# A change to a kernel

A Trainium2 kernel in raw Bass. Each change is traced through the code before it is run; then its result is given, and at the end why.

## The inputs

From the reference program:

~~~python
kernel_name = 'mk_xattn_seq_d2_seqx_r8_f318a0'
~~~

The reference program's inputs, by name, type and shape:

~~~text
x: float32 [64, 64, 128]
ctx_1024: float32 [64, 64, 128]
mask_BxS2_ik0: int32 [64, 64]
L0_xattn_w_qkv: float32 [128, 384]
L0_xattn_b_qkv: float32 [384]
L0_xattn_w_ckv: float32 [128, 256]
L0_xattn_b_ckv: float32 [256]
L0_xattn_g1: float32 [128]
L0_xattn_be1: float32 [128]
L0_xattn_g2: float32 [128]
L0_xattn_be2: float32 [128]
L0_xattn_gf: float32 [128]
L0_xattn_bf: float32 [128]
L0_xattn_w1: float32 [128, 512]
L0_xattn_b1: float32 [512]
L0_xattn_w2: float32 [512, 128]
L0_xattn_b2: float32 [128]
L1_xattn_ln_w: float32 [128]
L1_xattn_ln_b: float32 [128]
L1_xattn_wq: float32 [128, 128]
L1_xattn_bq: float32 [128]
L1_xattn_wk: float32 [128, 128]
L1_xattn_bk: float32 [128]
L1_xattn_wv: float32 [128, 128]
L1_xattn_bv: float32 [128]
L1_xattn_wo: float32 [128, 128]
L1_xattn_bo: float32 [128]
~~~

## The kernel

This version passes the check below. Parts that the changes do not touch are left out, as marked.

~~~python
from collections import namedtuple
from contextlib import ExitStack
import concourse.bass as bass
from concourse import mybir
ALU = mybir.AluOpType
ACT = mybir.ActivationFunctionType
AX_X = mybir.AxisListType.X
F32 = mybir.dt.float32
F16 = mybir.dt.float16
BF16 = mybir.dt.bfloat16
I32 = mybir.dt.int32
P = 128
B, T, D = 64, 64, 128
H, DH, F = 16, 8, 512
CB = 8
CHUNKS = B // CB
TOK = CB * T
TILES = TOK // P
FC = F // P
G = 4
HG = H // G
PARTS = 2
TERMS = 3
# ... lines 24 to 26 left out
PAIRS = H // 2
VW = 16
TOPS = 32
# ... lines 30 to 32 left out
N_VEC = 12 + FC
KEYMASK = 32768.0
FILL = 16 * TERMS * G
Body = namedtuple("Body", "reg base")
FIRST, LAST = -1, CHUNKS
SLOTS = 12
STARTS = ((FIRST, 8), (0, 8), (LAST, 4))
LAG = {"in": -1, "ffn": 0, "out": 1}
def after(i, n=1):
    return Body(i.reg, i.base + n)
def chunk(stage, i):
    return i.base - LAG[stage] + (0 if i.reg is None else i.reg)
def odd(stage, i):
    return (i.base - LAG[stage]) % 2
def runs(stage, i):
    return i.reg is not None or 0 <= i.base - LAG[stage] < CHUNKS
def unit_stage(t):
    return "ffn" if t < 5 else "out" if t < 9 else "in"
# ... lines 51 to 54 left out
def ahead(i, t, n):
    for _ in range(n):
        i, t = (after(i), 0) if t == SLOTS - 1 else (i, t + 1)
# ... lines 58 to 84 stand in the diff
POOLED = [("keep", "ffn"), ("mask_row", "ffn"), ("gain", "ffn"), ("offset", "ffn"), ("x1_b2", "ffn"),
          ("x2_bo", "ffn")]
SIDES = []
for _t in range(SLOTS):
    if _t in NAT:
# ... lines 90 to 102 stand in the diff
        whole = sum(happens(n, s, a) for a in range(FIRST, b) for n, s in events if who in (None, READER.get(n)))
        part = [e for e in events[:names.index(name) + 1] if who in (None, READER.get(e[0]))]
        return whole + sum(happens(n, s, b) for n, s in part if b >= FIRST)
    n = upto(i.base)
    if i.reg is None:
        return n
    period = len([e for e in events if who in (None, READER.get(e[0]))])
    assert n > 0 and upto(i.base + 1) - n == period
    return i.reg * period + n
def some(count):
    return not isinstance(count, int) or count > 0
# ... lines 114 to 121 left out
C_IDB, C_EQ, C_HK, C_HQ = 0, P, 2 * P, 2 * P + T
# ... lines 123 to 144 left out
def xattn_program(nc, io, consts, out):
    ctx = ExitStack()
    with ctx:
        def sb(name, shape, dt=F32):
            return ctx.enter_context(nc.sbuf_tensor(name, shape, dt))
        def two(name, shape, dt=F32):
            return [sb(f"{name}{n}", shape, dt) for n in (0, 1)]
        def sem(name):
            return ctx.enter_context(nc.semaphore(name))
# ... lines 154 to 156 left out
        w2 = sb("w2", [P, FC, D])
        w_t = sb("w_t", [P, 4, D])
        vectors = sb("vectors", [N_VEC, P])
        cols = sb("cols", [P, N_VEC])
        (G1, BE1, GF, BF, LW, LB, BQ0, BK0, BKC, BQ1, BK1, BV1) = range(12)
# ... lines 162 to 173 left out
        identity_b = cstb[:, C_IDB:C_IDB + P]
# ... lines 175 to 179 left out
        normed_t = sb("normed_t", [P, TOK])
        normed_f = sb("normed_f", [P, TILES, D])
        normed_ft = sb("normed_ft", [P, TOK])
        ctx_t = two("ctx_t", [P, TOK])
        q_part = sb("q_part", [P, PARTS, TOK], F16)
        q_diag = sb("q_diag", [P, PARTS, CB, HG, T], F16)
        k_part = sb("k_part", [P, PARTS, CB, 2, T], F16)
        k1_part = sb("k1_part", [P, PARTS, TOK], F16)
        q_stack = two("q_stack", [P, G, CB, HG * T], F16)
        k_stack = two("k_stack", [P, G, CB, 2 * T], F16)
        q1_stack = sb("q1_stack", [P, G, CB, HG * T], F16)
        k1_stack = sb("k1_stack", [P, G, TOK], F16)
# ... lines 192 to 199 stand in the diff
        var_eps = {n: sb(f"var_eps_{n}", [P, TILES]) for n, _ in NORMS}
        rstd = {n: sb(f"rstd_{n}", [P, TILES]) for n, _ in NORMS}
        o_t = sb("o_t", [P, 4, 2, T])
        rden = sb("rden", [P, 32])
        o_nat = sb("o_nat", [P, 2, D])
        x1 = two("x1", [P, TILES, D])
        x2 = two("x2", [P, TILES, D])
        hidden = sb("hidden", [P, FC, TOK])
        k1_full = sb("k1_full", [P, TOK])
        mix_t = sb("mix_t", [P, TOK])
        mask_in = sb("mask_in", [P, TOK], I32)
        keep = sb("keep", [P, TOK])
        mask_row = two("mask_row", [P, TOK], F16)
        result = sb("result", [P, TILES, D])
        w_nat = k1_full
# ... lines 215 to 221 stand in the diff
        s_cols_read = sem("s_cols_read")
        s_wt = sem("s_wt")
        s_wt_read = sem("s_wt_read")
        s_setup = sem("s_setup")
        s_cast = sem("s_cast")
        s_x = sem("s_x")
        s_ctx = sem("s_ctx")
        s_mask = sem("s_mask")
        s_taken = sem("s_taken")
        s_var = sem("s_var")
        s_rstd = sem("s_rstd")
        s_norm = sem("s_norm")
        s_job = sem("s_job")
        s_act_job = sem("s_act_job")
        s_dve_job = sem("s_dve_job")
        s_hi = sem("s_hi")
        s_diag = sem("s_diag")
        s_k1_lo = sem("s_k1_lo")
        s_kst = sem("s_kst")
        s_qst = sem("s_qst")
        s_k1st = sem("s_k1st")
        s_q1st = sem("s_q1st")
# ... lines 244 to 249 stand in the diff
        s_o_t = sem("s_o_t")
        s_side = sem("s_side")
        s_side_read = sem("s_side_read")
        s_x1 = sem("s_x1")
        s_stored = sem("s_stored")
        s_step = sem("s_step")
        tokens = lambda a: a.rearrange("(c t b) q d -> c (b q) t d", c=CHUNKS, b=2)
# ... lines 257 to 288 left out
        def _(sp):
            def fill(stack, part, order, filled, terms=range(TERMS)):
                for t in terms:
                    for g in range(G):
                        rows = slice(HG * DH * g, HG * DH * (g + 1))
                        sp.dma_start(stack[HG * DH * t:HG * DH * (t + 1), g], part[rows, order[t]]).then_inc(filled, 16)
            def body(i):
                diag = q_diag[:].rearrange("p a b h q -> p a b (h q)")
                if runs("in", i):
                    c = chunk("in", i)
                    n_before = nth(RESIDUALS, after(i, -1), 5)
                    if some(n_before):
                        sp.wait_ge(s_x1, n_before)
                    sp.dma_start(x_in[odd("in", i)][:], x_d[c]).then_inc(s_x, 16)
                    if i.base != FIRST:
                        sp.wait_ge(s_act_job, nth(JOBS, after(i, -1), "ctx_t", "act"))
                    sp.dma_start(ctx_in[:], ctx_d[c]).then_inc(s_ctx, 16)
                if i.base == FIRST:
                    for dst, src in first_loads:
                        sp.dma_start(dst, src).then_inc(s_const, 16)
                if runs("ffn", i):
                    n_before = nth(POOLED, after(i, -1), "mask_row")
                    if some(n_before):
# ... lines 312 to 318 stand in the diff
                if runs("in", i):
                    sp.wait_ge(s_dve_job, nth(JOBS, i, "k0", "dve"))
                    fill(k_stack[odd("in", i)], k_part[:].rearrange("p a b s k -> p a b (s k)"), K_PART, s_kst)
                    sp.wait_ge(s_diag, nth(DIAGS, i, "q0_hi"))
                    fill(q_stack[odd("in", i)], diag, Q_PART, s_qst, (0, 1))
                    sp.wait_ge(s_diag, nth(DIAGS, i, "q0"))
                    fill(q_stack[odd("in", i)], diag, Q_PART, s_qst, (2,))
                if runs("ffn", i):
                    sp.wait_ge(s_k1_lo, chunk("ffn", i) + 1)
                    fill(k1_stack, k1_part, K_PART, s_k1st)
                    sp.dma_start(k1_stack[ROWS:ROWS + 1], mask_row[odd("ffn", i)][ROWS:ROWS + 1].unsqueeze(1).broadcast_to(
                        [1, G, TOK])).then_inc(s_k1st, 16)
                if runs("out", i):
                    sp.wait_ge(s_dve_job, nth(JOBS, i, "out", "dve"))
                    sp.dma_start(out_d[chunk("out", i)], result[:]).then_inc(s_stored, 16)
            pipeline(sp, body)
            sp.wait_ge(s_stored, 16 * (CHUNKS + 1))
# ... lines 336 to 342 stand in the diff
            def set_up():
                nc.gpsimd.memset(keep[:], 0.0).then_inc(s_stored, 16)
# ... lines 345 to 353 left out
            def body(i):
                if i.base == FIRST:
                    for dst, src in late_loads:
                        nc.gpsimd.dma_start(dst, src).then_inc(s_late, 16)
# ... lines 358 to 364 stand in the diff
                    pool.wait_ge(s_late, N_LATE)
                if runs("ffn", i):
                    o = odd("ffn", i)
                    nc.gpsimd.tensor_scalar(keep[:], mask_in[:], 0, 0, ALU.is_equal, ALU.is_equal).then_inc(s_pool, 1)
                    nc.gpsimd.tensor_scalar(mask_row[o][:], mask_in[:], 0, -KEYMASK, ALU.is_equal,
                                            ALU.mult).then_inc(s_pool, 1)
                    root(i, "x1")
                    pool.wait_ge(s_norm, nth(NORMS, i, "x1"))
                    nc.gpsimd.tensor_tensor(normed_f[:], normed_f[:], rows(row_g2), ALU.mult).then_inc(s_pool, 1)
                    pool.wait_ge(s_pool, nth(POOLED, i, "gain"))
                    nc.gpsimd.tensor_tensor(normed_f[:], normed_f[:], rows(row_be2), ALU.add).then_inc(s_pool, 1)
                    root(i, "x1_again")
                    nc.gpsimd.tensor_tensor(x1[o][:], x1[o][:], rows(row_b2), ALU.add).then_inc(s_pool, 1)
                    root(i, "x2")
# ... lines 379 to 385 stand in the diff
                act.wait_ge(s_job, nth(JOBS, i, name))
                return dense_bank[BANK[name]]
            def exp(i, t):
                act.wait_ge(s_scores_k, nth(UNITS, i, t))
                for n in (0, 1):
                    ins = nc.scalar.activation(
# ... lines 392 to 397 stand in the diff
                    act.wait_ge(s_side, nth(SIDES, i, ("nat", t)))
                half_of = (t + 1) % 2
                if layer(t) == 0:
                    dst = o_t[:, :, half_of, :].rearrange("p (s a) q -> p a s q", s=2)
                    src = mixed[:, 0:256].rearrange("p (a s q) -> p a s q", a=2, s=2)
                else:
                    dst = o_t[:, :, half_of, :]
                    src = mixed[:, 0:256].rearrange("p (g q) -> p g q", g=G)
                nc.scalar.copy(dst, src).then_inc(s_o_t, 1)
# ... lines 407 to 413 stand in the diff
                    side[:, 0:2 * P].rearrange("p (s t q) -> p s t q", s=2, t=2), ACT.Identity,
                    bias=cols[:, BV1:BV1 + 1]).then_inc(s_side_read, 1)
            def high(i, name, dst, src, bias):
                nc.scalar.activation(dst, src, ACT.Identity, bias=cols[:, bias:bias + 1]).then_inc(s_hi, 1)
            def keys(name, i):
                return job(i, name)[:].rearrange("p (b k) -> p b k", k=T)
            def scaled(i, name, dst, gain, offset):
# ... lines 421 to 470 stand in the diff
                        mix(i, t)
                    dense(i, t, "a")
                    dense(i, t, "b")
                    if unit:
                        copy_mixed(i, t)
                    if (i.base, t) == (FIRST, 11):
                        act.wait_ge(s_wt, 1)
                        nc.scalar.copy(w_t[:].rearrange("p w n -> p (w n)"), dense_bank[1][:]).then_inc(s_wt_read, 1)
            act.wait_ge(s_cols, 1)
            nc.scalar.copy(cols[:], query_bank[1][:, 0:N_VEC]).then_inc(s_cols_read, 1)
            act.wait_ge(s_cols_read, 1)
            act.wait_ge(s_setup, N_FILLS)
            pipeline(act, body)
        @block.tensor
        def _(pe):
# ... lines 486 to 489 left out
            def open_job(i, name):
                before, other = job_before(i, name)
                if before.base >= FIRST:
                    who = READER[other]
                    pe.wait_ge(s_act_job if who == "act" else s_dve_job, nth(JOBS, before, other, who))
                return dense_bank[BANK[name]]
            def transposes(i, name, src):
# ... lines 497 to 499 left out
                ins.then_inc(s_job, 1)
            def product(i, name, w, src):
                b = open_job(i, name)
                nc.tensor.matmul(b[:], w, src[:], start=True, stop=True).then_inc(s_job, 1)
            def by_tokens(i, name, src_t, w):
                b = open_job(i, name)
                for n in range(TILES):
                    ins = nc.tensor.matmul(b[:, n * D:(n + 1) * D], src_t[:, n * P:(n + 1) * P], w, start=True,
                                           stop=True)
# ... lines 509 to 541 stand in the diff
                if (t, where) == (8, "b") and runs("ffn", i):
# ... lines 543 to 566 stand in the diff
                    pe.wait_ge(s_kst if t == 9 else s_k1st, (FILL if t == 9 else FILL + 16) * (c + 1))
                    pe.wait_ge(s_qst if t == 9 else s_q1st, FILL * (c + 1))
                for n in (0, 1):
                    n_before = 2 * (nth(UNITS, i, t) - 1) - 1 + n
                    if some(n_before):
                        pe.wait_ge(s_taken, n_before)
                    if layer(t) == 0:
                        nc.tensor.matmul(
                            query_bank[n][:].rearrange("p (a k) -> p a k", a=4)[:, :, 0:T], eye_query,
                            hide_key.unsqueeze(1).broadcast_to([P, 4, T]), start=True, stop=False,
                            skip_group_check=True)
                        for a in range(4):
                            g, half_of = 2 * n + a // 2, a % 2
                            ins = nc.tensor.matmul(
                                query_bank[n][:, a * P:(a + 1) * P],
                                q_stack[o][0:ROWS, g, b, P * half_of:P * half_of + P],
                                k_stack[o][0:ROWS, g, b, :], start=False, stop=(a == 3),
                                skip_group_check=True)
                    else:
                        s = 2 * b + n
                        for a in range(PAIRS):
                            ins = nc.tensor.matmul(
                                query_bank[n][:, a * T:(a + 1) * T],
                                q1_stack[:, a // 2, s, P * (a % 2):P * (a % 2) + P],
                                k1_stack[:, a // 2, s * T:(s + 1) * T], start=(a == 0), stop=(a == PAIRS - 1),
                                skip_group_check=True)
                    ins.then_inc(s_scores_q, 1)
            def by_key(i, t):
                b, o = place(t), odd(unit_stage(t), i)
                for n in (0, 1):
                    for m in (0, 1):
# ... lines 598 to 601 left out
                        else:
                            for s in (0, 1):
                                at = 2 * b + s
                                nc.tensor.matmul(
# ... lines 606 to 625 stand in the diff
                if some(n_before):
                    pe.wait_ge(s_side_read, n_before)
                for n in range(4):
                    ins = nc.tensor.transpose(side[:, n * P:(n + 1) * P], o_t[:, n].rearrange("p b q -> p (b q)"),
                                              identity)
                ins.then_inc(s_side, 1)
            def to_features(i, t):
                n_before = nth(SIDES, i, ("back", t)) - 1
                if some(n_before):
                    pe.wait_ge(s_side_read, n_before)
                for s in (0, 1):
                    ins = nc.tensor.transpose(side[:, s * P:(s + 1) * P], o_nat[:, s, :], identity)
                ins.then_inc(s_side, 1)
            def values(i, t):
                pe.wait_ge(s_probs, nth(UNITS, i, t))
                n_before = nth(UNITS, i, t) - 1
                if some(n_before):
                    pe.wait_ge(s_o_t, n_before)
# ... lines 644 to 651 left out
                else:
                    for h in range(H):
                        j, g = h % 4, h // 4
                        ins = nc.tensor.matmul(
                            mixed[32 * j:32 * j + 32, T * g:T * g + T],
                            v1[:, b, h].rearrange("p s w -> p (s w)"), pr[:, h, :], start=True, stop=True)
                ins.then_inc(s_mixed, 1)
            def body(i):
                for t in range(SLOTS):
                    unit = runs(unit_stage(t), i)
                    if (i.base, t) == (FIRST, 8):
                        pe.wait_ge(s_cast, 4)
                        pe.wait_ge(s_setup, N_FILLS)
# ... lines 665 to 670 stand in the diff
                        to_tokens(i, t)
# ... lines 672 to 685 stand in the diff
                                                      identity)
                        ins.then_inc(s_wt, 1)
# ... lines 688 to 690 left out
        def _(dve):
            steps = [0]
            def step(ins):
                steps[0] += 1
                ins.then_inc(s_step, 1)
                dve.wait_ge(s_step, steps[0])
            def set_up():
                dve.wait_ge(s_const, N_CONST)
                dve.wait_ge(s_late, N_LATE)
                dve.wait_ge(s_setup, N_FILLS)
# ... lines 701 to 704 left out
            def job(i, name):
                dve.wait_ge(s_job, nth(JOBS, i, name))
                return dense_bank[BANK[name]]
            def flat(a):
                return a[:].rearrange("p t d -> p (t d)")
            def norm_stats(i, name, src):
# ... lines 711 to 716 left out
                nc.vector.tensor_scalar(var_eps[name][:], mean_var[name][:, :, 1], EPS, None,
                                        ALU.add).then_inc(s_var, 1)
# ... lines 719 to 724 left out
            def low(i, name, src, bias, hi, lo):
                dve.wait_ge(s_hi, nth(HIGHS, i, name))
                nc.vector.scalar_tensor_tensor(out=lo, in0=src, scalar=cols[:, bias:bias + 1], in1=hi, op0=ALU.add,
                                               op1=ALU.subtract).then_inc(s_dve_job, 1)
            def diagonal(a):
                for s in range(HG):
                    ins = nc.vector.tensor_scalar(
                        q_diag[:, a, :, s, :], q_part[:, a, :].rearrange("p (b q) -> p b q", q=T),
                        hh_mask[:, s:s + 1], None, ALU.mult)
                ins.then_inc(s_diag, 1)
# ... lines 735 to 741 stand in the diff
                    nc.vector.tensor_reduce(maxima[:, w * n:w * n + w],
# ... lines 743 to 754 stand in the diff
                    o, tile = odd(NAT[t], i), place(t - 1) // 2
                    nat = side[:].rearrange("p (s e) -> p s e", s=2)
                    for s in (0, 1):
                        ins = nc.vector.reciprocal(rden[:, 8 * s:8 * s + 8], nat[:, s, VW * s + DH:256:32])
                    step(ins)
                    for s in (0, 1):
                        num = nat[:, s].rearrange("p (a w) -> p a w", w=32)[:, :, VW * s:VW * s + DH]
                        ins = nc.vector.tensor_tensor(
                            o_nat[:, 0, :].rearrange("p (a s d) -> p a s d", s=2, d=DH)[:, :, s, :], num,
                            rden[:, 8 * s:8 * s + 8].unsqueeze(2).broadcast_to([P, PAIRS, DH]), ALU.mult)
                    ins.then_inc(s_side_read, 1)
                    dve.wait_ge(s_side_read, nth(SIDES, i, ("nat", t)))
                    nc.vector.tensor_tensor(x1[o][:, tile, :], x_in[o][:, tile, :], o_nat[:, 0, :],
                                            ALU.add).then_inc(s_x1, 1)
                else:
                    nat = side[:].rearrange("p (h s w) -> p h s w", h=H, s=2)
                    both = rden[:].rearrange("p (h s) -> p h s", s=2)
                    step(nc.vector.reciprocal(both, nat[:, :, :, DH]))
                    for s in (0, 1):
                        ins = nc.vector.tensor_tensor(
# ... lines 775 to 813 stand in the diff
                        ALU.add).then_inc(s_dve_job, 1)
                if (t, where) == (5, "a") and runs("ffn", i):
                    dve.wait_ge(s_x1, nth(RESIDUALS, i, 5))
# ... lines 817 to 852 stand in the diff
                    unit = runs(unit_stage(t), i) or (i.base, t) in STARTS
                    if (i.base, t) == (FIRST, 8):
# ... lines 855 to 869 stand in the diff
        "L0_xattn_g1", "L0_xattn_be1", "L0_xattn_g2", "L0_xattn_be2", "L0_xattn_gf", "L0_xattn_bf", "L0_xattn_w1",
        "L0_xattn_b1", "L0_xattn_w2", "L0_xattn_b2", "L1_xattn_ln_w", "L1_xattn_ln_b", "L1_xattn_wq", "L1_xattn_bq",
# ... lines 872 to 887 left out
~~~

## The check

Each version is built for the chip and then run in the instruction-level simulator with its race detector on. The run must end, and the outputs must be finite and agree with the reference within bounds. A version can fail by a data race, a semaphore race, a deadlock, NaN or inf, wrong values, a read of memory that it has not written, or a refusal by the build. The simulator fills memory that was never written with NaN and refuses most reads of bytes that still belong to an earlier tile.

## Change 1, to the kernel above

~~~diff
--- before.py
+++ after.py
@@ -58,27 +58,24 @@
         if not runs(unit_stage(t), i):
             return None
     return i, t
-def behind(i, t):
-    return (i, t - 1) if t else (after(i, -1), SLOTS - 1)
 JOB_LIST = [
-    ("q1", 0, "a", "out", 1, "dve"),
-    ("ctx_t", 1, "a", "in", 0, "act"), ("k_ctx", 1, "b", "in", 0, "dve"),
-    ("x_t", 2, "a", "in", 0, "act"), ("k0", 2, "b", "in", 0, "dve"),
-    ("q0", 3, "a", "in", 0, "dve"),
-    ("v0a", 4, "a", "in", 0, "dve"), ("v0b", 5, "a", "in", 0, "dve"),
-    ("f_t", 7, "b", "ffn", 1, "act"),
+    ("ctx_t", 0, "b", "in", 0, "act"), ("k_ctx", 1, "a", "in", 0, "dve"),
+    ("x_t", 1, "b", "in", 0, "act"), ("k0", 2, "a", "in", 0, "dve"),
+    ("q0", 2, "b", "in", 0, "dve"),
+    ("v0a", 3, "a", "in", 0, "dve"), ("v0b", 4, "a", "in", 0, "dve"),
+    ("k1", 6, "a", "ffn", 1, "dve"), ("f_t", 7, "b", "ffn", 1, "act"),
     ("w1_0", 8, "b", "ffn", 0, "act"), ("w1_1", 8, "b", "ffn", 1, "act"),
     ("w1_2", 8, "b", "ffn", 0, "act"), ("w1_3", 8, "b", "ffn", 1, "act"),
-    ("w2", 9, "b", "ffn", 0, "dve"), ("k1", 10, "a", "ffn", 1, "dve"),
-    ("v1", 10, "b", "ffn", 0, "act"), ("x2_t", 11, "b", "ffn", 1, "act"),
-    ("out", 11, "c", "out", 1, "dve")]
+    ("v1", 9, "a", "ffn", 0, "act"), ("w2", 9, "b", "ffn", 1, "dve"),
+    ("out", 11, "a", "out", 0, "dve"), ("x2_t", 11, "a", "ffn", 1, "act"),
+    ("q1", 11, "b", "ffn", 1, "dve")]
 JOBS = [(name, stage) for name, _, _, stage, _, _ in JOB_LIST]
 BANK = {name: bank for name, _, _, _, bank, _ in JOB_LIST}
 READER = {name: who for name, _, _, _, _, who in JOB_LIST}
 UNITS = [(t, unit_stage(t)) for t in range(SLOTS)]
 NORMS = [("x", "in"), ("x1", "ffn"), ("x1_again", "ffn"), ("x2", "ffn")]
-HIGHS = [("q1", "out"), ("k_ctx", "in"), ("k0", "in"), ("q0", "in"), ("k1", "ffn")]
-DIAGS = [("q1_hi", "out"), ("q1", "out"), ("q0_hi", "in"), ("q0", "in")]
+HIGHS = [("k_ctx", "in"), ("k0", "in"), ("q0", "in"), ("k1", "ffn"), ("q1", "ffn")]
+DIAGS = [("q1", "out"), ("q0_hi", "in"), ("q0", "in"), ("q1_hi", "ffn")]
 NAT = {1: "ffn", 3: "ffn", 5: "ffn", 7: "out", 9: "out", 11: "in"}
 BACK = (8, 10)
 RESIDUALS = [(t, NAT[t]) for t in (1, 3, 5, 11)]
@@ -90,13 +87,8 @@
         SIDES.append((("nat", _t), NAT[_t]))
     if _t in BACK:
         SIDES.append((("back", _t), "out"))
-    SIDES.append((("top", _t), "top"))
 def happens(name, stage, b):
-    i = Body(None, b)
-    if stage == "top":
-        t = name[1]
-        return (runs(unit_stage(t), i) or (b, t) in STARTS) and ahead(i, t, 1) is not None
-    return runs(stage, i)
+    return runs(stage, Body(None, b))
 def nth(events, i, name, who=None):
     names = [e[0] for e in events]
     def upto(b):
@@ -192,8 +184,8 @@
         v0 = two("v0", [P, CB, H, VW])
         v1 = sb("v1", [P, TILES, H, 2, VW])
         probs = two("probs", [P, H, T])
-        top = sb("top", [P, 2, PAIRS])
-        top_rep = two("top_rep", [P, TOPS], BF16)
+        top = two("top", [P, 2, PAIRS])
+        top_rep = [sb(f"top_rep{n}", [P, TOPS], BF16) for n in range(3)]
         top_row = two("top_row", [P, P], BF16)
         stat6 = sb("stat6", [P, TILES, 6])
         mean_var = {n: sb(f"mean_var_{n}", [P, TILES, 2]) for n, _ in NORMS}
@@ -215,7 +207,7 @@
         spread_in = hidden
         bank = [ctx.enter_context(nc.psum_tensor(f"bank{n}", [P, 512], F32)) for n in range(8)]
         query_bank, key_bank, dense_bank, side, mixed = bank[0:2], bank[2:4], bank[4:6], bank[6], bank[7]
-        side_rows = side[0:TOPS, 0:P // 2].bitcast(BF16)
+        turned = mixed[0:TOPS, 256:256 + P // 2].bitcast(BF16)
         s_const = sem("s_const")
         s_late = sem("s_late")
         s_cols = sem("s_cols")
@@ -244,6 +236,8 @@
         s_pool = sem("s_pool")
         s_scores_q = sem("s_scores_q")
         s_top = sem("s_top")
+        s_turned = sem("s_turned")
+        s_row = sem("s_row")
         s_scores_k = sem("s_scores_k")
         s_probs = sem("s_probs")
         s_mixed = sem("s_mixed")
@@ -312,7 +306,7 @@
                         sp.wait_ge(s_pool, n_before)
                     sp.dma_start(mask_in[:], mask_d[chunk("ffn", i)].partition_broadcast(P)).then_inc(s_mask, 16)
                 if runs("out", i):
-                    sp.wait_ge(s_diag, nth(DIAGS, i, "q1_hi"))
+                    sp.wait_ge(s_diag, nth(DIAGS, after(i, -1), "q1_hi"))
                     fill(q1_stack, diag, Q_PART, s_q1st, (0, 1))
                     sp.wait_ge(s_diag, nth(DIAGS, i, "q1"))
                     fill(q1_stack, diag, Q_PART, s_q1st, (2,))
@@ -336,7 +330,7 @@
         @block.gpsimd
         def _(pool):
             fills = [(half[:], -0.5), (v0[0][:], 0.0), (v0[1][:], 0.0), (top_row[0][:], 0.0), (top_row[1][:], 0.0),
-                     (top_rep[0][:], 0.0), (top_rep[1][:], 0.0)]
+                     (top_rep[0][:], 0.0), (top_rep[1][:], 0.0), (top_rep[2][:], 0.0)]
             fills += [(v0[n][:, :, :, DH:DH + 1], 1.0) for n in (0, 1)]
             fills += [(v1[:], 0.0), (v1[0:T, :, :, 0, DH:DH + 1], 1.0), (v1[T:P, :, :, 1, DH:DH + 1], 1.0),
                       (k1_stack[ROWS:P], 0.0), (q1_stack[ROWS:P], 0.0), (q1_stack[ROWS:ROWS + 1], KEYMASK)]
@@ -358,7 +352,7 @@
                     set_up()
                 if runs("ffn", i):
                     pool.wait_ge(s_mask, 16 * (chunk("ffn", i) + 1))
-                    pool.wait_ge(s_dve_job, nth(JOBS, after(i, -1), "out", "dve"))
+                    pool.wait_ge(s_dve_job, nth(JOBS, after(i, -1), "q1", "dve"))
                 if runs("in", i):
                     root(i, "x")
                 if i.base == 0:
@@ -379,7 +373,7 @@
                     pool.wait_ge(s_norm, nth(NORMS, i, "x2"))
                     nc.gpsimd.tensor_tensor(x2[o][:], x2[o][:], rows(row_bo), ALU.add).then_inc(s_pool, 1)
             pipeline(pool, body)
-        N_FILLS = 15
+        N_FILLS = 16
         @block.scalar
         def _(act):
             def job(i, name):
@@ -392,6 +386,9 @@
                         probs[t % 2][:, 8 * n:8 * n + 8].rearrange("p h q -> p (h q)"), key_bank[n][:],
                         ACT.Exp, scale=SCALE)
                 ins.then_inc(s_probs, 1)
+            def copy_rows(i, t):
+                act.wait_ge(s_turned, nth(UNITS, i, t))
+                nc.scalar.copy(top_row[t % 2][0:TOPS], turned).then_inc(s_row, 1)
             def copy_mixed(i, t):
                 act.wait_ge(s_mixed, nth(UNITS, i, t))
                 if t % 2:
@@ -407,7 +404,7 @@
             def mix(i, t):
                 act.wait_ge(s_side, nth(SIDES, i, ("back", t)))
                 if i.base > 0:
-                    act.wait_ge(s_job, nth(JOBS, after(i, -1), "out"))
+                    act.wait_ge(s_job, nth(JOBS, after(i, -1), "q1"))
                 at = 2 * P * BACK.index(t)
                 nc.scalar.activation(
                     mix_t[:, at:at + 2 * P].rearrange("p (t s q) -> p s t q", t=2, s=2),
@@ -421,50 +418,50 @@
                 nc.scalar.activation(dst[:], job(i, name)[:], ACT.Identity, scale=cols[:, gain:gain + 1],
                                      bias=cols[:, offset:offset + 1]).then_inc(s_act_job, 1)
             def dense(i, t, where):
-                if (t, where) == (0, "a") and runs("out", i):
-                    n_before = nth(DIAGS, after(i, -1), "q0")
-                    if some(n_before):
-                        act.wait_ge(s_diag, n_before)
-                    high(i, "q1", q_part[:, 0], job(i, "q1")[:], BQ1)
+                if (t, where) == (0, "b") and runs("in", i):
+                    nc.scalar.copy(ctx_t[odd("in", i)][:], job(i, "ctx_t")[:]).then_inc(s_act_job, 1)
                 if (t, where) == (1, "a") and runs("in", i):
-                    nc.scalar.copy(ctx_t[odd("in", i)][:], job(i, "ctx_t")[:]).then_inc(s_act_job, 1)
-                if (t, where) == (1, "b") and runs("in", i):
                     if i.base > FIRST:
                         act.wait_ge(s_kst, FILL * chunk("in", i))
                     high(i, "k_ctx", k_part[:, 0, :, 1, :], keys("k_ctx", i), BKC)
+                if (t, where) == (1, "b") and runs("in", i):
+                    scaled(i, "x_t", normed_t, G1, BE1)
                 if (t, where) == (2, "a") and runs("in", i):
-                    scaled(i, "x_t", normed_t, G1, BE1)
+                    high(i, "k0", k_part[:, 0, :, 0, :], keys("k0", i), BK0)
                 if (t, where) == (2, "b") and runs("in", i):
-                    high(i, "k0", k_part[:, 0, :, 0, :], keys("k0", i), BK0)
-                if (t, where) == (3, "a") and runs("in", i):
                     n_before = nth(DIAGS, i, "q1")
                     if some(n_before):
                         act.wait_ge(s_diag, n_before)
                     high(i, "q0", q_part[:, 0], job(i, "q0")[:], BQ0)
+                if (t, where) == (6, "a") and runs("ffn", i):
+                    act.wait_ge(s_dve_job, nth(JOBS, i, "k1", "dve"))
+                    if i.base > 0:
+                        act.wait_ge(s_k1st, (FILL + 16) * chunk("ffn", i))
+                    nc.scalar.copy(k1_part[:, 0], k1_full[:]).then_inc(s_hi, 1)
                 if (t, where) == (7, "b") and runs("ffn", i):
                     scaled(i, "f_t", normed_ft, GF, BF)
                 if (t, where) == (8, "b") and runs("ffn", i):
                     if i.base > 0:
-                        act.wait_ge(s_job, nth(JOBS, after(i, -1), "out"))
+                        act.wait_ge(s_job, nth(JOBS, after(i, -1), "q1"))
                     for f in range(FC):
                         nc.scalar.activation(hidden[:, f, :], job(i, f"w1_{f}")[:], ACT.Gelu,
                                              bias=cols[:, B1 + f:B1 + f + 1]).then_inc(s_act_job, 1)
-                if (t, where) == (10, "a") and runs("ffn", i):
-                    act.wait_ge(s_dve_job, nth(JOBS, i, "k1", "dve"))
-                    if i.base > 0:
-                        act.wait_ge(s_k1st, (FILL + 16) * chunk("ffn", i))
-                    nc.scalar.copy(k1_part[:, 0], k1_full[:]).then_inc(s_hi, 1)
-                if (t, where) == (10, "b") and runs("ffn", i):
+                if (t, where) == (9, "a") and runs("ffn", i):
                     src = job(i, "v1")[:].rearrange("p (t h d) -> p t h d", t=TILES, d=DH)
                     for s in (0, 1):
                         r = slice(T * s, T * s + T)
                         ins = nc.scalar.copy(v1[r, :, :, s, 0:DH], src[r])
                     ins.then_inc(s_act_job, 1)
+                if (t, where) == (11, "a") and runs("ffn", i):
+                    scaled(i, "x2_t", normed_ft, LW, LB)
                 if (t, where) == (11, "b") and runs("ffn", i):
-                    scaled(i, "x2_t", normed_ft, LW, LB)
+                    act.wait_ge(s_diag, nth(DIAGS, i, "q0"))
+                    high(i, "q1", q_part[:, 0], job(i, "q1")[:], BQ1)
             def body(i):
                 for t in range(SLOTS):
                     unit = runs(unit_stage(t), i)
+                    if (unit or (i.base, t) in STARTS) and ahead(i, t, 1):
+                        copy_rows(*ahead(i, t, 1))
                     if unit:
                         exp(i, t)
                     if t in BACK and runs("out", i):
@@ -509,33 +506,32 @@
                 ins.then_inc(s_job, 1)
             def dense(i, t, where):
                 o = odd("in", i)
-                if (t, where) == (0, "a") and runs("out", i):
-                    pe.wait_ge(s_act_job, nth(JOBS, after(i, -1), "x2_t", "act"))
-                    product(i, "q1", w_t[:, 0, :], normed_ft)
-                if (t, where) == (1, "a") and runs("in", i):
+                if (t, where) == (0, "b") and runs("in", i):
                     pe.wait_ge(s_ctx, 16 * (chunk("in", i) + 1))
                     transposes(i, "ctx_t", ctx_in)
-                if (t, where) == (1, "b") and runs("in", i):
+                if (t, where) == (1, "a") and runs("in", i):
                     pe.wait_ge(s_act_job, nth(JOBS, i, "ctx_t", "act"))
                     product(i, "k_ctx", w_ckv[:, 0:D], ctx_t[o])
-                if (t, where) == (2, "a") and runs("in", i):
+                if (t, where) == (1, "b") and runs("in", i):
                     pe.wait_ge(s_norm, nth(NORMS, i, "x"))
                     transposes(i, "x_t", normed)
-                if (t, where) == (2, "b") and runs("in", i):
+                if (t, where) == (2, "a") and runs("in", i):
                     pe.wait_ge(s_act_job, nth(JOBS, i, "x_t", "act"))
                     product(i, "k0", w_qkv[:, D:2 * D], normed_t)
-                if (t, where) == (3, "a") and runs("in", i):
+                if (t, where) == (2, "b") and runs("in", i):
                     product(i, "q0", w_qkv[:, 0:D], normed_t)
-                if t in (4, 5) and where == "a" and runs("in", i):
-                    name = ("v0a", "v0b")[t - 4]
+                if t in (3, 4) and where == "a" and runs("in", i):
+                    name = ("v0a", "v0b")[t - 3]
                     b = open_job(i, name)
                     for n in range(4):
-                        at = slice((4 * (t - 4) + n) * T, (4 * (t - 4) + n + 1) * T)
+                        at = slice((4 * (t - 3) + n) * T, (4 * (t - 3) + n + 1) * T)
                         nc.tensor.matmul(b[0:T, n * D:(n + 1) * D], normed_t[:, at], w_qkv[:, 2 * D:3 * D],
                                          start=True, stop=True)
                         ins = nc.tensor.matmul(b[T:P, n * D:(n + 1) * D], ctx_t[o][:, at], w_ckv[:, D:2 * D],
                                                start=True, stop=True)
                     ins.then_inc(s_job, 1)
+                if (t, where) == (6, "a") and runs("ffn", i):
+                    product(i, "k1", w_t[:, 1, :], ctx_t[odd("ffn", i)])
                 if (t, where) == (7, "b") and runs("ffn", i):
                     pe.wait_ge(s_norm, nth(NORMS, i, "x1_again"))
                     transposes(i, "f_t", normed_f)
@@ -543,24 +539,24 @@
                     pe.wait_ge(s_act_job, nth(JOBS, i, "f_t", "act"))
                     for f in range(FC):
                         product(i, f"w1_{f}", w1[:, f * P:(f + 1) * P], normed_ft)
+                if (t, where) == (9, "a") and runs("ffn", i):
+                    by_tokens(i, "v1", ctx_t[odd("ffn", i)], w_t[:, 2, :])
                 if (t, where) == (9, "b") and runs("ffn", i):
                     b = open_job(i, "w2")
-                    pe.wait_ge(s_act_job, nth(JOBS, i, "w1_3", "act"))
                     for n in range(TILES):
                         for f in range(FC):
                             ins = nc.tensor.matmul(b[:, n * D:(n + 1) * D], hidden[:, f, n * P:(n + 1) * P],
                                                    w2[:, f, :], start=(f == 0), stop=(f == FC - 1))
                     ins.then_inc(s_job, 1)
-                if (t, where) == (10, "a") and runs("ffn", i):
-                    product(i, "k1", w_t[:, 1, :], ctx_t[odd("ffn", i)])
-                if (t, where) == (10, "b") and runs("ffn", i):
-                    by_tokens(i, "v1", ctx_t[odd("ffn", i)], w_t[:, 2, :])
-                if (t, where) == (11, "b") and runs("ffn", i):
+                if (t, where) == (11, "a") and runs("out", i):
+                    pe.wait_ge(s_side_read, nth(SIDES, i, ("back", 10)))
+                    by_tokens(i, "out", mix_t, w_t[:, 3, :])
+                if (t, where) == (11, "a") and runs("ffn", i):
                     pe.wait_ge(s_norm, nth(NORMS, i, "x2"))
                     transposes(i, "x2_t", normed_f)
-                if (t, where) == (11, "c") and runs("out", i):
-                    pe.wait_ge(s_side_read, nth(SIDES, i, ("back", 10)))
-                    by_tokens(i, "out", mix_t, w_t[:, 3, :])
+                if (t, where) == (11, "b") and runs("ffn", i):
+                    pe.wait_ge(s_act_job, nth(JOBS, i, "x2_t", "act"))
+                    product(i, "q1", w_t[:, 0, :], normed_ft)
             def by_query(i, t):
                 c, b, o = chunk(unit_stage(t), i), place(t), odd(unit_stage(t), i)
                 if t in (5, 9):
@@ -606,20 +602,23 @@
                                     key_bank[n][T * s:T * s + T, 256 * m:256 * m + 256],
                                     k1_stack[:, 2 * n + m, at * T:(at + 1) * T], q1_stack[:, 2 * n + m, at, :],
                                     start=(m == 0), stop=False, skip_group_check=True)
-                j, slot = behind(i, t)
-                pe.wait_ge(s_side_read, nth(SIDES, j, ("top", slot)))
+                if ahead(i, t, 1):
+                    top_to_rows(*ahead(i, t, 1))
+                pe.wait_ge(s_row, nth(UNITS, i, t))
                 to_keys = C_S1 if layer(t) else C_S0
                 for a in range(PAIRS):
                     ins = nc.tensor.matmul(key_bank[a // 4][:, P * (a % 4):P * (a % 4) + P],
                                            spread[:, to_keys + P * a:to_keys + P * a + P], top_row[t % 2][:],
                                            start=False, stop=(a % 4 == 3), skip_group_check=True)
                 ins.then_inc(s_scores_k, 1)
-            def top_to_rows(i, t, slot):
+            def top_to_rows(i, t):
                 pe.wait_ge(s_top, nth(UNITS, i, t))
-                n_before = nth(SIDES, slot[0], ("top", slot[1])) - 1
+                n_before = nth(UNITS, i, t) - 2
                 if some(n_before):
-                    pe.wait_ge(s_side_read, n_before)
-                nc.tensor.transpose(side_rows, top_rep[t % 2][:], identity_b).then_inc(s_side, 1)
+                    pe.wait_ge(s_o_t, n_before)
+                if some(n_before + 1):
+                    pe.wait_ge(s_row, n_before + 1)
+                nc.tensor.transpose(turned, top_rep[t % 3][:], identity_b).then_inc(s_turned, 1)
             def to_tokens(i, t):
                 pe.wait_ge(s_o_t, nth(UNITS, i, t) - 1 if runs(unit_stage(t), i) else nth(UNITS, i, t))
                 n_before = nth(SIDES, i, ("nat", t)) - 1
@@ -665,6 +664,8 @@
                         pe.wait_ge(s_late, N_LATE)
                     if (i.base, t) in STARTS:
                         by_query(i, t + 1)
+                        by_query(i, t + 2)
+                        top_to_rows(i, t + 1)
                     if unit:
                         by_key(i, t)
                     if t in NAT and runs(NAT[t], i):
@@ -672,14 +673,11 @@
                     if t in BACK and runs("out", i):
                         to_features(i, t)
                     dense(i, t, "a")
-                    if (unit or (i.base, t) in STARTS) and ahead(i, t, 1):
-                        top_to_rows(*ahead(i, t, 1), (i, t))
-                    if (unit or (i.base, t) in STARTS) and ahead(i, t, 2):
-                        by_query(*ahead(i, t, 2))
+                    if (unit or (i.base, t) in STARTS) and ahead(i, t, 3):
+                        by_query(*ahead(i, t, 3))
                     dense(i, t, "b")
                     if unit:
                         values(i, t)
-                    dense(i, t, "c")
                     if (i.base, t) == (FIRST, 11):
                         for n in range(4):
                             ins = nc.tensor.transpose(dense_bank[1][:, n * D:(n + 1) * D], w_nat[:, n * D:(n + 1) * D],
@@ -735,7 +733,7 @@
             def take_top(i, t):
                 dve.wait_ge(s_scores_q, 2 * nth(UNITS, i, t) - 1)
                 w = 4 if layer(t) == 0 else 8
-                maxima = top[:].rearrange("p n a -> p (n a)")
+                maxima = top[t % 2][:].rearrange("p n a -> p (n a)")
                 for n in (0, 1):
                     if n == 1:
                         dve.wait_ge(s_scores_q, 2 * nth(UNITS, i, t))
@@ -743,12 +741,9 @@
                                             query_bank[n][:].rearrange("p (a k) -> p a k", a=w), AX_X, ALU.max,
                                             negate=True).then_inc(s_taken, 1)
                 dve.wait_ge(s_taken, 2 * nth(UNITS, i, t))
-                step(nc.vector.tensor_copy(top_rep[t % 2][:, 0:2 * w], maxima[:, 0:2 * w]))
-                nc.vector.tensor_tensor(top_rep[t % 2][:, 2 * w:4 * w], maxima[:, 0:2 * w],
-                                        top_rep[t % 2][:, 0:2 * w], ALU.subtract).then_inc(s_top, 1)
-            def copy_rows(i, t, slot):
-                dve.wait_ge(s_side, nth(SIDES, slot[0], ("top", slot[1])))
-                nc.vector.tensor_copy(top_row[t % 2][0:TOPS], side_rows).then_inc(s_side_read, 1)
+                step(nc.vector.tensor_copy(top_rep[t % 3][:, 0:2 * w], maxima[:, 0:2 * w]))
+                nc.vector.tensor_tensor(top_rep[t % 3][:, 2 * w:4 * w], maxima[:, 0:2 * w],
+                                        top_rep[t % 3][:, 0:2 * w], ALU.subtract).then_inc(s_top, 1)
             def normalize(i, t):
                 dve.wait_ge(s_side, nth(SIDES, i, ("nat", t)))
                 if layer(t - 1) == 0:
@@ -775,39 +770,35 @@
                             o_nat[:, s, :].rearrange("p (h d) -> p h d", d=DH), nat[:, :, s, 0:DH],
                             both[:, :, s].unsqueeze(2).broadcast_to([P, H, DH]), ALU.mult)
                     ins.then_inc(s_side_read, 1)
+            def by_key_rows(a):
+                return a.rearrange("p (b k) -> p b k", k=T)
             def dense(i, t, where):
                 o, f = odd("in", i), odd("ffn", i)
                 if (t, where) == (0, "a") and runs("out", i):
-                    low(i, "q1", job(i, "q1")[:], BQ1, q_part[:, 0], q_part[:, 1])
-                    dve.wait_ge(s_qst, FILL * (chunk("ffn", i) + 1 if runs("ffn", i) else CHUNKS))
-                    diagonal(0)
-                if (t, where) == (0, "b") and runs("out", i):
-                    dve.wait_ge(s_dve_job, nth(JOBS, i, "q1", "dve"))
+                    dve.wait_ge(s_dve_job, nth(JOBS, after(i, -1), "q1", "dve"))
                     diagonal(1)
-                if (t, where) == (1, "a") and runs("in", i):
+                if (t, where) == (0, "b") and runs("in", i):
                     dve.wait_ge(s_x, 16 * (chunk("in", i) + 1))
                     norm_stats(i, "x", x_in[o])
-                if (t, where) == (1, "b") and runs("in", i):
-                    low(i, "k_ctx", job(i, "k_ctx")[:].rearrange("p (b k) -> p b k", k=T), BKC,
-                        k_part[:, 0, :, 1, :], k_part[:, 1, :, 1, :])
+                if (t, where) == (1, "a") and runs("in", i):
                     if i.base > FIRST:
-                        dve.wait_ge(s_job, nth(JOBS, after(i, -1), "out"))
+                        dve.wait_ge(s_job, nth(JOBS, after(i, -1), "q1"))
                     norm_rows(i, "x", x_in[o], normed)
+                    low(i, "k_ctx", by_key_rows(job(i, "k_ctx")[:]), BKC, k_part[:, 0, :, 1, :], k_part[:, 1, :, 1, :])
+                if (t, where) == (2, "a") and runs("in", i):
+                    low(i, "k0", by_key_rows(job(i, "k0")[:]), BK0, k_part[:, 0, :, 0, :], k_part[:, 1, :, 0, :])
                 if (t, where) == (2, "b") and runs("in", i):
-                    low(i, "k0", job(i, "k0")[:].rearrange("p (b k) -> p b k", k=T), BK0, k_part[:, 0, :, 0, :],
-                        k_part[:, 1, :, 0, :])
-                if (t, where) == (3, "a") and runs("in", i):
                     low(i, "q0", job(i, "q0")[:], BQ0, q_part[:, 0], q_part[:, 1])
                     if i.base > 0:
                         dve.wait_ge(s_q1st, FILL * (chunk("out", i) + 1))
                     elif i.base > FIRST:
                         dve.wait_ge(s_qst, FILL * chunk("in", i))
                     diagonal(0)
-                if (t, where) == (3, "b") and runs("in", i):
+                if (t, where) == (3, "a") and runs("in", i):
                     dve.wait_ge(s_dve_job, nth(JOBS, i, "q0", "dve"))
                     diagonal(1)
-                if t in (4, 5) and where == "a" and runs("in", i):
-                    name, b = ("v0a", "v0b")[t - 4], 4 * (t - 4)
+                if t in (3, 4) and where == "ab"[t == 3] and runs("in", i):
+                    name, b = ("v0a", "v0b")[t - 3], 4 * (t - 3)
                     nc.vector.tensor_tensor(
                         v0[o][:, b:b + 4, :, 0:DH], job(i, name)[:].rearrange("p (b h d) -> p b h d", b=4, d=DH),
                         row_bv0[:].rearrange("p (h d) -> p h d", d=DH).unsqueeze(1).broadcast_to([P, 4, H, DH]),
@@ -817,36 +808,40 @@
                     norm_stats(i, "x1", x1[f])
                 if (t, where) == (5, "b") and runs("ffn", i):
                     if i.base > 0:
-                        dve.wait_ge(s_job, nth(JOBS, after(i, -1), "out"))
+                        dve.wait_ge(s_job, nth(JOBS, after(i, -1), "q1"))
                     norm_rows(i, "x1", x1[f], normed_f)
+                if (t, where) == (6, "a") and runs("ffn", i):
+                    if i.base > 0:
+                        dve.wait_ge(s_hi, nth(HIGHS, after(i, -1), "k1"))
+                    dve.wait_ge(s_pool, nth(POOLED, i, "keep"))
+                    nc.vector.scalar_tensor_tensor(
+                        out=k1_full[:], in0=job(i, "k1")[:], scalar=cols[:, BK1:BK1 + 1], in1=keep[:], op0=ALU.add,
+                        op1=ALU.mult).then_inc(s_dve_job, 1)
                 if (t, where) == (6, "b") and runs("ffn", i):
                     dve.wait_ge(s_pool, nth(POOLED, i, "offset"))
                     norm_stats(i, "x1_again", normed_f)
                 if (t, where) == (7, "a") and runs("ffn", i):
                     norm_rows(i, "x1_again", normed_f, normed_f)
+                if (t, where) == (8, "b") and runs("ffn", i):
+                    dve.wait_ge(s_hi, nth(HIGHS, i, "k1"))
+                    nc.vector.tensor_tensor(k1_part[:, 1], k1_full[:], k1_part[:, 0], ALU.subtract).then_inc(s_k1_lo, 1)
                 if (t, where) == (9, "b") and runs("ffn", i):
                     dve.wait_ge(s_pool, nth(POOLED, i, "x1_b2"))
                     nc.vector.tensor_tensor(flat(x2[f]), job(i, "w2")[:], flat(x1[f]), ALU.add).then_inc(s_dve_job, 1)
                     dve.wait_ge(s_dve_job, nth(JOBS, i, "w2", "dve"))
                     norm_stats(i, "x2", x2[f])
                 if (t, where) == (10, "a") and runs("ffn", i):
-                    if i.base > 0:
-                        dve.wait_ge(s_hi, nth(HIGHS, after(i, -1), "k1"))
-                    dve.wait_ge(s_pool, nth(POOLED, i, "keep"))
-                    nc.vector.scalar_tensor_tensor(
-                        out=k1_full[:], in0=job(i, "k1")[:], scalar=cols[:, BK1:BK1 + 1], in1=keep[:], op0=ALU.add,
-                        op1=ALU.mult).then_inc(s_dve_job, 1)
-                if (t, where) == (10, "b") and runs("ffn", i):
                     norm_rows(i, "x2", x2[f], normed_f)
-                if (t, where) == (11, "a") and runs("ffn", i):
-                    dve.wait_ge(s_hi, nth(HIGHS, i, "k1"))
-                    nc.vector.tensor_tensor(k1_part[:, 1], k1_full[:], k1_part[:, 0], ALU.subtract).then_inc(s_k1_lo, 1)
-                if (t, where) == (11, "c") and runs("out", i):
+                if (t, where) == (11, "a") and runs("out", i):
                     dve.wait_ge(s_pool, nth(POOLED, after(i, -1), "x2_bo"))
                     if i.base > 1 or i.reg is not None:
                         dve.wait_ge(s_stored, 16 * (chunk("out", i) + 1))
                     nc.vector.tensor_tensor(flat(result), job(i, "out")[:], flat(x2[odd("out", i)]),
                                             ALU.add).then_inc(s_dve_job, 1)
+                if (t, where) == (11, "b") and runs("ffn", i):
+                    low(i, "q1", job(i, "q1")[:], BQ1, q_part[:, 0], q_part[:, 1])
+                    dve.wait_ge(s_qst, FILL * (chunk("in", i) + 1 if runs("in", i) else CHUNKS))
+                    diagonal(0)
             def body(i):
                 steps[0] = 0
                 for t in range(SLOTS):
@@ -855,15 +850,13 @@
                         set_up()
                     if (i.base, t) in STARTS:
                         take_top(i, t + 1)
+                        take_top(i, t + 2)
                     if t in NAT and runs(NAT[t], i):
                         normalize(i, t)
                     dense(i, t, "a")
-                    if unit and ahead(i, t, 1):
-                        copy_rows(*ahead(i, t, 1), (i, t))
-                    if unit and ahead(i, t, 2):
-                        take_top(*ahead(i, t, 2))
+                    if unit and ahead(i, t, 3):
+                        take_top(*ahead(i, t, 3))
                     dense(i, t, "b")
-                    dense(i, t, "c")
                 dve.sem_clear(s_step)
             pipeline(dve, body)
 _INS = ["x", "ctx_1024", "mask_BxS2_ik0", "L0_xattn_w_qkv", "L0_xattn_b_qkv", "L0_xattn_w_ckv", "L0_xattn_b_ckv",
~~~

### Trace

1. Hunks, in order.
 - `behind` removed; `JOB_LIST` reordered with banks and readers altered; `HIGHS` and `DIAGS` reordered; "top" entries leave `SIDES`, and `happens` is simplified.
 - `top` doubled, `top_rep` tripled; `side_rows` (bank 6) becomes `turned`, i.e. `mixed[0:TOPS, 256:320]` (bank 7) read as BF16; new `s_turned`, `s_row`.
 - SP: the first q1 fill waits for the previous body's `q1_hi`. Pool: one more fill, `N_FILLS` 16, wait on "q1" instead of "out".
 - Scalar: new `copy_rows`; dense jobs moved. Tensor: jobs moved, `w1_3` wait dropped, `top_to_rows` inside `by_key`, queries three slots ahead.
 - Vector: `take_top` three ahead, `copy_rows` gone, k1 at slot 6, `k1_part[:, 1]` at (8,"b") instead of (11,"a"), q1 at 11/0.

2. Fill count. Half, two v0, two top_row and three top_rep make 8; two v0 ones make 10; v1 three times makes 13; the k1/q1 stack fills make 16. This equals `N_FILLS = 16`. SBUF growth is about 128 bytes a partition.

3. Job order. The Tensor queue issues ctx_t 0b, k_ctx 1a, x_t 1b, k0 2a, q0 2b, v0a 3a, v0b 4a, k1 6a, f_t 7b, w1 8b, v1 9a, w2 9b, out then x2_t 11a, q1 11b: the list's order. Vector readers go k_ctx, k0, q0, v0a (3b), v0b (4a), k1, w2, out, q1: also the list's order. Scalar readers agree. The `DIAGS` order q1 (0a), q0_hi (2b), q0 (3a), q1_hi (11b) matches the Vector code.

4. Does w2 lose its wait on `hidden`? The removed line waited for w1_3. w2 is now in bank 1, whose previous job in the list is w1_3, read by "act", so `open_job` waits for that `s_act_job` count. The body of `job_before` is not printed; its use in `open_job` as the bank's previous reader carries this.

5. Is bank 7 shared safely? `turned` uses columns 256 to 319 and the values use 0 to 255, but a bank collision goes by bank and quadrant. `top_to_rows(t+1)` waits for `s_o_t` at n(t)-1, so `copy_mixed(t-1)` is done, and for `s_row` at n(t). `values(t)` waits for `s_probs` of t, and on Scalar `copy_rows(t+1)` is issued before `exp(t)`. The Trainium skill's PSUM page calls the ScalarE queue strict FIFO, so that copy finishes before the signal. The transpose clears has_written bits in quadrant 0 of bank 7, but the printed layer-1 values use `start=True, stop=True` each and nothing is left accumulating across it; the layer-0 value lines are left out.

6. Legality of `copy_rows`: ScalarE reads BF16 from PSUM at an aligned address and writes BF16 to SBUF, which is allowed. Shapes are [32,128] on both sides.

7. Reuse of the small buffers. `take_top(t+3)` overwrites `top_rep[t%3]`, read by the transpose in `by_key(t-1)`; it waits for scores of t+3, issued in slot t after that transpose. `copy_rows(t+1)` overwrites `top_row[(t+1)%2]`, last read in `by_key(t-1)`; `s_turned` of t+1 comes from `by_key(t)`, later on Tensor.

8. Starts. At (FIRST,8), `by_query(9)`, `by_query(10)`, `top_to_rows(9)` and then `by_query(11)` pair with take_top 9, 10, 11 and Scalar's copy 9. For unit 9, n=1, giving no wait of either kind. Slot 9 asks for `s_row` ≥ 1, which copy 9 supplies. (0,8) and (LAST,4) behave alike, since slots 8 and 4 are not units there.

9. Could the new lookahead deadlock? `by_query(t+3)` in slot t needs take_top(t+2), done by Vector in slot t-1 after dense "a". Vector's dense "a" of slot t-1 needs Tensor's jobs of slot t-1 only. Unit 5's stacks are needed at slot 2; the q1 fills depend on Vector's 11b and 0a, both earlier. No cycle shows.

10. Stacks. `q1_stack` is refilled after q1_hi of the previous body, which follows job q1 at Tensor 11b, after all of that body's layer-1 units. `q_diag[:, 0]` at 11b waits for `s_qst`. Both are ordered.

11. `k1_stack` is a single buffer. SP refills it on `sp.wait_ge(s_k1_lo, chunk("ffn", i) + 1)` alone. Formerly the increment sat at Vector (11,"a"), after job w2 of slot 9, hence after units 5 to 8. Now it sits at (8,"b"), while `by_key(8)` at Tensor slot 8 still reads `k1_stack` of the previous chunk. What orders the two?

12. Middle trip, e.g. body 3: Vector in slot 8 runs `take_top(*ahead(i, t, 3))` before dense "b". That is unit 11, whose scores Tensor issues in slot 8 after `by_key(8)`. MATMULs complete in program order, so the read is over before `s_k1_lo` rises. Ordered, though only by this side effect.

13. Body 7 (base CHUNKS-1): "out" runs with chunk 6, "ffn" with chunk 7, "in" would be chunk 8 and does not run. `ahead(i, 8, 3)` meets slot 9, stage "in", and returns None; likewise from slots 6 and 7. Vector's last take_top is unit 8, in slot 5.

14. Vector's remaining waits in body 7 before 8b: `normalize` of slot 7 waits for `to_tokens(7)`, issued before `by_key(8)`; 7a takes `norm_rows` x1_again from Pool's root; 8b waits for `s_hi` of k1, given by Scalar at slot 6. None follows `by_key(8)`.

15. Tensor, on the contrary, holds at 7b for `s_norm` of x1_again, which Vector gives in 7a. Vector may then go straight to 8b and raise `s_k1_lo` to 8. SP has its earlier waits met (mask; q1 fills at slots 11/0) and starts filling all of `k1_stack`. Meanwhile Tensor runs the f_t transposes, `values(7)`, then `by_key(8)` reading `k1_stack[:, 2 * n + m, at * T:(at + 1) * T]` for batches 6 and 7 as both operand and source of chunk 6's scores.

16. No semaphore connects that read to those DMA writes. In body 0 there is no layer-1 unit, and in LAST there is no "ffn"; body 7 is the one exposed.

17. Weighing: all other moves close. The forecast is an unordered DMA write against a Tensor read of `k1_stack` in body 7, a data race the detector should report even if the values come out right.

Verdict before the run: it fails with a data race (chance of passing: 14 in 100).

### Result

The version failed with a data race.

~~~text
RaceCondition: Single-core race (core 0)
READ(k1_stack) without proper synchronization with prior op WRITE(k1_stack) that updates s_k1st to 1472, but this READ only waited on s_k1st >= 1456. The prior op is SDMA packets on HWDGE queue of SP (qSPDynamicHW) engines 0,1,2,3,4,5,6,7,8,9,10,11,12,13,14,15 (#415 on engine 0).
Prior Instruction I-364 :  SP DMACopy wait:S[s_k1_lo]>=8 out=[dt.float16@k1_stack_set:[[2048, 32], [1, 512]]] in=[dt.float16@k1_part_set:[[1024, 32], [1, 512]]] queue=qSPDynamicHW mode=Copy oob_is_err=True cce_op=AluOpType.bypass single_packet=False ant_dge_precooked=False  update:S[s_k1st]+=16
Current Instruction I-3907 :  PE Matmult out=[dt.float32@bank2_set:[[512, 64], [1, 256]]] in=[dt.float16@q1_stack_set+1536:[[8192, 128], [1, 256]], dt.float16@k1_stack_set+384:[[2048, 128], [1, 64]]] start_tensor_calc=True stop_tensor_calc=False tile_size=(128, 64) tile_position=(0, 0) 
~~~

## Trying a fix

Steps 11 to 16 found it. SP's I-364 waits only for `s_k1_lo` >= 8 and makes `s_k1st` 1472, which is 7 * 208 + 16; PE's I-3907 waited for 1456, chunk 6's fills. With `k1_stack` a single buffer, a repair must put `by_key(8)` before the refill; SP waiting on its `s_scores_k` does so directly.

~~~diff
--- before.py
+++ after.py
@@ -320,4 +320,5 @@
                 if runs("ffn", i):
                     sp.wait_ge(s_k1_lo, chunk("ffn", i) + 1)
+                    sp.wait_ge(s_scores_k, nth(UNITS, i, 8))
                     fill(k1_stack, k1_part, K_PART, s_k1st)
                     sp.dma_start(k1_stack[ROWS:ROWS + 1], mask_row[odd("ffn", i)][ROWS:ROWS + 1].unsqueeze(1).broadcast_to(
~~~

`s_scores_k` rises on the last matmul of `by_key(8)`, behind every read of the old `k1_stack`, in every body. In body 0 the count stops at unit 4, so nothing absent is awaited. SP has already issued the fills that slots up to 8 need, and the new ones are first needed by `by_query(5)` in a later slot, so no cycle appears. The remaining risk is a fault in the tail of body 7 or in LAST, which the run had not reached. Chance of passing: 86 in 100.

The patched version passed the check.

The run confirms that ordering the refill behind unit 8's reads removes the race and that no other fault shows; the patched version was not run on a chip. The patch cures the fault. The middle trips already had this order by step 12, so the wait adds order only in body 7; moving the increment back to (11,"a") would also order it, though that was not run. "in every body" is too wide: bodies FIRST and 0 run no unit 8, and FIRST does not fill `k1_stack`.

## Why change 1 failed

Bytes of a buffer may be overwritten only after the last read of what they hold. Before the change, the increment at (11,"a") followed the w2 job of Tensor 9b, which comes after `by_key(8)`. The Trainium skill's TensorE page says that matmuls complete in program order, so a count raised by a later matmul covers those reads.

On a chip the DMA could overwrite keys mid-read in the failing version; whether values would change was not run.

The trace in hindsight. The forecast was right by the right cause. Steps 11 to 16 decided it, and they hold.

Step 1 says the readers in `JOB_LIST` were altered, but every job keeps its reader; the banks of w2 and out change, and q1's stage. Step 1 also calls `top_rep` tripled, but it goes from two buffers to three. Step 9 says that Vector's dense "a" needs Tensor's jobs only, but it also waits, among others, for Scalar's `s_hi` in slots 1 and 2 and for Pool's `s_pool` in slots 6 and 11. Step 14's list leaves out the waits of Vector's 5b, 6a and 6b; none of them follows `by_key(8)` either. The forecast does not rest on these.

Step 4 leans on the left-out `job_before`, step 5 on the layer-0 values and step 14 on `norm_rows`. The patched version passes with the other moves intact, which settles the doubts of steps 4 to 10 for the simulator only.

To carry over. When a producer's increment moves to an earlier slot, list every reader of the buffer that the increment releases for refill, find what puts each before the refill, and trace the first and last trips separately, where lookahead work that orders the middle trips by accident may not run.
